# A change to a kernel

A Trainium2 kernel in raw Bass. Each change is traced through the code before it is run; then its result is given, and at the end why.

## The inputs

From the reference program:

~~~python
kernel_name = 'mk_gnn_ffn_d1_gnn_r8_331f6f'
~~~

The reference program's inputs, by name, type and shape:

~~~text
x: float32 [1250, 512]
src: int32 [21250]
dst: int32 [21250]
L0_gnn_W1: float32 [512, 2048]
L0_gnn_b1: float32 [2048]
L0_gnn_W2: float32 [2048, 512]
L0_gnn_b2: float32 [512]
L0_ffn_wg: float32 [512, 16]
L0_ffn_w0: float32 [16, 512, 1024]
L0_ffn_w1: float32 [16, 512, 1024]
L0_ffn_wo: float32 [16, 1024, 512]
~~~

## The kernel

This version passes the check below. Parts that the changes do not touch are left out, as marked.

~~~python
from contextlib import ExitStack
import concourse.bass as bass
from concourse import mybir
F32 = mybir.dt.float32
F32R = mybir.dt.float32r
F16 = mybir.dt.float16
BF16 = mybir.dt.bfloat16
I32 = mybir.dt.int32
ALU = mybir.AluOpType
ACT = mybir.ActivationFunctionType
AX_X = mybir.AxisListType.X
P = 128
GROUP = 64
LN_EPS = 1e-5
NORM_EPS = 1e-12
SLOTS = 224
SB = SLOTS - P
NO_NODE = 1300
def gnn_moe_kernel(nc, x, src, dst, W1, b1, W2, b2, wg, w0, w1, wo, out):
    N, D = x.shape
    H = W1.shape[1]
    NE = src.shape[0]
    X, _, M = w0.shape
    NT = -(-N // P)
    NP = NT * P
    LAST = N - (NT - 1) * P
    KT, HT, MT = D // P, H // P, M // P
    G = D // GROUP
    ET = -(-NE // P)
    EB = ET - P
    EFULL = NE // P - P
    EREST = NE - (NE // P) * P
    W = 16
    PAIR = 2 * W
    NV = NP // W
    NW = NP // PAIR
    U = 4
    SETS = 4
    BATCH = 8
    SPAN = 6
    SLOT_TILE = (0, 1, 1, 2, 2, 3, 3, 4, 5)
    K = len(SLOT_TILE)
    EC = -(-(ET + SPAN) // U) * U
    MAXG = -(-ET // U)
    SPREAD = 256
    HW = NT * W
    LEAD = 24
    WHOLE = -(-(ET - LEAD) // BATCH)
    FETCH = 8
    BMAX = (2 * N + X * SLOTS) // SLOTS
    NIDX = BMAX + 1
    NCH = [(0, 512), (512, 512), (1024, NP - 1024)]
    CCH = [(0, 512), (512, 512), (1024, N - 1024)]
    ZC = 256
    NZ = NP // ZC
    HQ = 2
    HG = HT // HQ
    ROUND = 1.5 * 2 ** 23
    assert NT == 10 and KT == 4 and MT == 8 and 0 < EB <= P and NE > 3 * P
    assert MAXG * U >= ET and HW < SPREAD and P % PAIR == 0 and 2 * WHOLE < NW and NW % FETCH == 0 and EC >= -(-ET // BATCH) * BATCH
    xn_rows = nc.dram_tensor("xn_rows", [N, D + X], F32).ap()
    with ExitStack() as ctx:
        def sb(name, shape, dt=F32):
            return ctx.enter_context(nc.sbuf_tensor(name, shape, dt))
        def sem(name):
            return ctx.enter_context(nc.semaphore(name))
        ARENA = 197632
        arena = ctx.enter_context(nc.sbuf_tensor("arena", [P, ARENA], mybir.dt.uint8))
        arena_base = nc.sbuf_base - ARENA
        def at(name, offset, shape, dt=F32):
            return nc.alloc_sbuf_tensor_at(name, shape, dt, offset=arena_base + offset)
        CT = at("CT", 0, [P, NT, NP])
# ... lines 73 to 93 left out
        erow = at("erow", 75264, [P, 4, P], I32)
        lo_i = at("lo_i", 77312, [P, 2, P], I32)
        hi_i = at("hi_i", 78336, [P, 2, P], I32)
        dl_i = at("dl_i", 79360, [P, 2, P], I32)
        x_in = at("x_in", 84992, [P, NT, D])
        wn_i = at("wn_i", 105472, [P, 2, P], I32)
        lo_f = at("lo_f", 106496, [P, 2, P], F16)
        key_hi = at("key_hi", 107520, [P, 2, P], F16)
# ... lines 102 to 131 left out
        LW = NT * X
        gate = at("gate", 71680, [P, 9, LW])
        btab = at("btab", 79360, [1, 32, X])
        btab2 = at("btab2", 101376, [1, 32, X])
        etab = at("etab", 81408, [P, X, X])
        oh_place = at("oh_place", 90112, [P, 2 * NT, SLOTS], F16)
        oh_block = at("oh_block", 99072, [P, 2 * NT, 32], F16)
        w_r = at("w_r", 0, [P, 3, 2, KT * 512], F32R)
        w_top = w_r.bitcast(BF16)
        w_l = at("w_l", 105472, [P, 3, 2, KT * 512], BF16)
        raw = [at(f"raw{i}", offset, [P, KT * 512])
               for i, offset in enumerate((146432, 154624, 162816, 130048, 138240, 71680))]
        xT_r = at("xT_r", 171008, [P, KT, SLOTS], F32R)
        xT_top = xT_r.bitcast(BF16)
        xT_l = at("xT_l", 85760, [P, KT, SLOTS], BF16)
        hT_r = at("hT_r", 174592, [P, MT, SLOTS], F32R)
        hT_top = hT_r.bitcast(BF16)
        hT_l = at("hT_l", 181760, [P, MT, SLOTS], F32R)
        h_f = at("h_f", 188928, [P, 2, 2, SLOTS])
        sil = at("sil", 92160, [P, 2, 2, SLOTS])
        grow = at("grow", 95744, [P, 2, D + X])
        part_sum = at("part_sum", 51200, [P, 2, D])
        new_sum = at("new_sum", 55296, [P, 2, D])
        z_b = at("z_b", 192512, [P, 2, HQ, ZC], BF16)
        z_f = at("z_f", 194560, [P, 2, ZC])
        assert NZ * ZC == NP and MT * P == 2 * 512 and KT * 512 == (MT // 2) * D
        ident = sb("ident", [P, P])
        minus_half = sb("minus_half", [P, 16])
        ln_sum = sb("ln_sum", [P, NT])
        ln_neg = sb("ln_neg", [P, NT])
        ln_sq = sb("ln_sq", [P, NT])
        ones = sb("ones", [P, P])
        run_table = sb("run_table", [1, NW], I32)
        mv = sb("mv", [P, NT, 2])
        st6 = sb("st6", [P, NT, 6])
        uneven = sb("uneven", [1, 2], I32)
        small = sb("small", [P, 2, NT])
        deg = sb("deg", [P, NT])
        dinv = sb("dinv", [P, NT])
        scl = sb("scl", [P, NT])
        b1c = sb("b1c", [P, HT])
# ... lines 173 to 186 left out
        slotf = sb("slotf", [P, 2, NT])
        tops = sb("tops", [P, 8, NT])
        bidx = sb("bidx", [P, 32])
        block_expert = sb("block_expert", [1, 34], I32)
        bef = sb("bef", [1, 34])
        block_tokens = sb("block_tokens", [1, 32], I32)
        tokens_f = sb("tokens_f", [1, 32])
        over_f = sb("over_f", [1, 32])
        width_f = sb("width_f", [1, 2, 32])
        ends_f = sb("ends_f", [1, 2])
        block_width = sb("block_width", [1, 32], I32)
        part_ends = sb("part_ends", [1, 2], I32)
        claim = sb("claim", [P, 3, 2, NIDX])
        idx_all = sb("idx_all", [P, NIDX, 4], I32)
        credit = sb("credit", [P, 16])
        table_load = sb("table_load", [P, 1])
        held = sb("held", [P, 4])
        idx_now = sb("idx_now", [P, 2], I32)
        idx_sum = sb("idx_sum", [P, 4], I32)
        share = sb("share", [P, 2])
        share_next = sb("share_next", [P, 2])
        ps = ctx.enter_context(nc.psum_tensor("ps", [P, 8, 512], F32))
        consts = sem("consts")
        edge_pad, x_pad = sem("edge_pad"), sem("x_pad")
        ld_edge, ld_x, ld_w1, ld_w2, ld_small = (sem(n) for n in ("ld_edge", "ld_x", "ld_w1", "ld_w2", "ld_small"))
        ld_xre = [sem(f"ld_xre{i}") for i in range(4)]
        dve = sem("dve")
        lo_ready, lo_turned = sem("lo_ready"), sem("lo_turned")
        below_ready, firsts_ps = sem("below_ready"), sem("firsts_ps")
        fits_ready, fits_ps = sem("fits_ready"), sem("fits_ps")
        sel_ready, selected = sem("sel_ready"), sem("selected")
        table_ready = sem("table_ready")
        key_turned, key_taken = sem("key_turned"), sem("key_taken")
        oh_ready = sem("oh_ready")
        any_ready, any_free = sem("any_ready"), sem("any_free")
        ln_summed, ln_negated, ln_squared = (sem(n) for n in ("ln_summed", "ln_negated", "ln_squared"))
        xs_made = sem("xs_made")
# ... lines 224 to 262 left out
        place_ready, slots_ps = sem("place_ready"), sem("slots_ps")
        gates_ready, st_gates, st_x2 = sem("gates_ready"), sem("st_gates"), sem("st_x2")
        idx_ready = sem("idx_ready")
        gath_a, gath_b = sem("gath_a"), sem("gath_b")
        g_trans = sem("g_trans")
        xT_done = sem("xT_done")
        ld_raw = [sem(f"ld_raw{i}") for i in range(6)]
        rounded = [sem(f"rounded{i}") for i in range(6)]
        rested = [sem(f"rested{i}") for i in range(6)]
        xT_round = sem("xT_round")
        wo_used = sem("wo_used")
        g_ps, u_ps = sem("g_ps"), sem("u_ps")
        silu_done = sem("silu_done")
        h_done = sem("h_done")
        h_round = sem("h_round")
        h_split = sem("h_split")
        yb_ps = sem("yb_ps")
        yb_done = sem("yb_done")
        sum_idx, share_taken, share_ready = sem("sum_idx"), sem("share_taken"), sem("share_ready")
        sum_got, sum_put = sem("sum_got"), sem("sum_put")
        HM = M // 2
        def columns(w, half):
            return lambda e: w[bass.ds(e, 1), :, half * HM:(half + 1) * HM].rearrange("o (k p) m -> p (o k) m", p=P)
        def rows(w, half):
            return lambda e: w[bass.ds(e, 1), half * HM:(half + 1) * HM, :].rearrange("o (j p) d -> p (o j) d", p=P)
        W0A, W1A, W0B, W1B, WOA, WOB = range(6)
        PLACE = ((0, 0), (1, 0), (0, 1), (1, 1), (2, 0), (2, 1))
        SOURCE = (columns(w0, 0), columns(w1, 0), columns(w0, 1), columns(w1, 1), rows(wo, 0), rows(wo, 1))
        PAIRS = MT // 2
        NARROW = 64
        FIRST_CONSTS, LOW_CONSTS, SEL_CONSTS, CONSTS = 3, 6, 21, 31
        AHEAD = 3
        DEG_0, ROW_0, COLS_0, TAKE_0, DINV_0, VARIANCES, DEG_1, SCL_0, ROW_1 = 17, 21, 24, 27, 30, 31, 33, 34, 37
        DINV_MADE = (1, 3, 4)
        CHUNK_PAIRS = [(lo + w) // PAIR for lo, w in NCH]
        CHUNK_TILES = [(lo // P, (lo + w) // P) for lo, w in NCH]
        block = ctx.enter_context(nc.Block())
        @block.sync
        def _(sp):
# ... lines 302 to 315 left out
            def load_group(g):
                sp.dma_start(raw1[:, :, :], W1[:, bass.ds(g * (HQ * P), HQ * P)].rearrange("(k p) h -> p k h", p=P)).then_inc(ld_w1, 16)
                sp.dma_start(raw2[:, :, :], W2[bass.ds(g * (HQ * P), HQ * P), :].rearrange("(h p) d -> p h d", p=P)).then_inc(ld_w2, 16)
            sp.wait_ge(xs_ready, NT)
            load_group(0)
# ... lines 321 to 324 left out
            def reload(t):
                n = P if t < NT - 1 else LAST
                sp.dma_start(x_re[0:n, t % 4, :], x[t * P:t * P + n, :]).then_inc(ld_xre[t % 4], 16)
# ... lines 328 to 331 left out
            def load(piece, e):
                sp.dma_start(raw[piece][:, :].rearrange("p (k m) -> p k m", m=512), SOURCE[piece](e)).then_inc(ld_raw[piece], 16)
# ... lines 334 to 352 left out
            def load_down(b):
                own = sp.value_load(block_expert[0:1, bass.ds(b, 1)], min_val=0, max_val=X - 1)
                for piece in (WOA, WOB):
                    sp.wait_ge(rested[piece], b + 1)
                    load(piece, own)
# ... lines 358 to 365 left out
        def _(pool):
# ... lines 367 to 373 left out
            g.memset(ident_h[:, :], 0.0).then_inc(consts, 1)
            pool.wait_ge(consts, 4)
            g.affine_select(out=ident_h[:, :], in_=ident_h[:, :], compare_op=ALU.not_equal, fill=1.0, base=0,
                            pattern=[[-1, P]], channel_multiplier=1).then_inc(consts, 1)
# ... lines 378 to 391 left out
            g.memset(ident[:, :], 0.0).then_inc(consts, 1)
            pool.wait_ge(consts, 25)
            g.affine_select(out=ident[:, :], in_=ident[:, :], compare_op=ALU.not_equal, fill=1.0, base=0,
                            pattern=[[-1, P]], channel_multiplier=1).then_inc(consts, 1)
# ... lines 396 to 400 left out
            g.iota(bidx[:, :], pattern=[[1, 32]], base=0, channel_multiplier=0,
                   allow_small_or_imprecise_dtypes=True).then_inc(consts, 1)
            pool.wait_ge(consts, CONSTS)
            g.affine_select(out=valid[:, :], in_=valid[:, :], compare_op=ALU.is_ge, fill=0.0, base=N - 1,
                            pattern=[[-P, NT]], channel_multiplier=-1).then_inc(consts, 1)
            def rsqrt(n, where, value, width):
                pool.wait_ge(rsqrt_in, n)
                g.tensor_tensor(where, value, minus_half[:, 0:width], ALU.pow).then_inc(rsqrt_out, 1)
            g.iota(tok[:, :], pattern=[[P, NT]], base=1, channel_multiplier=1,
# ... lines 410 to 413 left out
            g.memset(upper_h[:, :], 1.0).then_inc(consts, 1)
            pool.wait_ge(consts, CONSTS + 5)
            g.affine_select(out=upper_h[:, :], in_=upper_h[:, :], compare_op=ALU.is_ge, fill=0.0, base=-1,
                            pattern=[[1, P]], channel_multiplier=-1).then_inc(consts, 1)
            g.tensor_tensor(tok[:, :], tok[:, :], valid[:, :], ALU.mult).then_inc(consts, 1)
            g.memset(claim[:, :, :, :], 0.0).then_inc(consts, 1)
            g.memset(share_next[:, :], 0.0).then_inc(consts, 1)
            pool.wait_ge(consts, CONSTS + 9)
            def rsqrt_degrees(q):
                a, b = CHUNK_TILES[q]
                rsqrt(DINV_MADE[q], dinv[:, a:b], deg[:, a:b], b - a)
# ... lines 425 to 427 left out
            rsqrt_degrees(2)
            pool.wait_ge(agg_ps, KT * len(NCH))
            g.memset(yacc[:, :, :], 0.0).then_inc(yacc_zero, 1)
            for t in range(NT):
                rsqrt(t + 5, pow_out[:, t % 2, :], pow_in[:, t % 2, :], G + 1)
            rsqrt(NT + 5, pow_out[:, :, G], pow_in[:, :, G], 2)
            def hold(c):
                g.tensor_tensor(held[:, c:c + 1], ones[:, 0:1], ones[:, 0:1], ALU.mult)
            def rows_at(table, idx, a):
                n = P if a == 0 else SB
                return dict(in_=table, out_offset=None, in_offset=bass.IndirectOffsetOnAxis(ap=idx[0:n, a:a + 1], axis=0))
            def fetch(b):
                pool.wait_ge(g_trans, b + 1)
                g.tensor_copy(idx_now[:, :], idx_all[:, bass.ds(b, 1), 0:2].rearrange("p o c -> p (o c)")).then_inc(idx_ready, 1)
                pool.wait_ge(idx_ready, b + 1)
                hold(0)
                g.indirect_dma_start(out=grow[:, 0, :], **rows_at(xn_rows, idx_now, 0)).then_inc(gath_a, 16)
                g.indirect_dma_start(out=grow[0:SB, 1, :], **rows_at(xn_rows, idx_now, 1)).then_inc(gath_b, 16)
            def take_share(b):
                own = pool.value_load(block_expert[0:1, bass.ds(b, 1)], min_val=0, max_val=X - 1)
                pool.wait_ge(g_trans, b + 2)
                g.tensor_copy(share_next[:, 0:1], grow[:, 0, bass.ds(own + D, 1)]).then_inc(share_taken, 1)
                g.tensor_copy(share_next[0:SB, 1:2], grow[0:SB, 1, bass.ds(own + D, 1)]).then_inc(share_taken, 1)
                pool.wait_ge(share_taken, b * 2 + 2)
            def use_share(b):
                g.tensor_copy(share[:, :], share_next[:, :]).then_inc(share_ready, 1)
            def fetch_sums(b):
                g.tensor_copy(idx_sum[:, :], idx_all[:, bass.ds(b, 1), :].rearrange("p o c -> p (o c)")).then_inc(sum_idx, 1)
                pool.wait_ge(sum_idx, b + 1)
                hold(1)
                g.indirect_dma_start(out=part_sum[:, 0, :], **rows_at(out, idx_sum, 0)).then_inc(sum_got, 16)
                g.indirect_dma_start(out=part_sum[0:SB, 1, :], **rows_at(out, idx_sum, 1)).then_inc(sum_got, 16)
            def put_sums(b):
                for a, n in ((0, P), (1, SB)):
                    pool.wait_ge(yb_done, b * 2 + 3 + a)
                    hold(2 + a)
                    g.indirect_dma_start(out=out, out_offset=bass.IndirectOffsetOnAxis(ap=idx_sum[0:n, 2 + a:3 + a], axis=0),
                                         in_=new_sum[0:n, a, :], in_offset=None, bounds_check=N - 1, oob_is_err=False).then_inc(sum_put, 16)
            pool.wait_ge(slots_ready, 1)
            pool.wait_ge(st_xn[0], 16 * (NT // 2))
            pool.wait_ge(st_xn[1], 16 * (NT // 2))
            pool.wait_ge(st_gates, 32)
            fetch(0)
            pool.wait_ge(st_x2, 16 * NT)
            pool.wait_ge(slots_ready, 2)
            fetch_sums(0)
            pool.wait_ge(blocks_ready, 1)
            last_block = pool.value_load(block_expert[0:1, 32:33], min_val=X - 1, max_val=BMAX - 1)
            take_share(0)
            use_share(0)
            fetch(1)
            with pool.Fori(0, last_block) as b:
                take_share(b + 1)
                fetch(b + 2)
                put_sums(b)
                use_share(b + 1)
                pool.wait_ge(sum_put, b * 32 + 32)
                fetch_sums(b + 1)
            put_sums(last_block)
        @block.scalar
        def _(act):
            s = nc.scalar
            def add_row(t):
                if t >= 2:
                    act.wait_ge(ln_summed, t - 1)
                s.activation(junk[:, t % 2, :], x_in[:, t, :], ACT.Copy, accum_out=ln_sum[:, t:t + 1]).then_inc(ln_summed, 1)
            def negate():
                act.wait_ge(ln_summed, NT)
                s.activation(ln_neg[:, :], ln_sum[:, :], ACT.Copy, scale=-1.0 / D).then_inc(ln_negated, 1)
                act.wait_ge(ln_negated, 1)
            def square(t):
                if t >= 2:
                    act.wait_ge(ln_squared, t - 1)
                s.activation(junk[:, t % 2, :], x_in[:, t, :], ACT.Square, bias=ln_neg[:, t:t + 1],
                             accum_out=ln_sq[:, t:t + 1]).then_inc(ln_squared, 1)
            def round_xs(t):
                act.wait_ge(xs_made, t + 1)
                s.activation(xs_r[:, t, :], xs_f[:, t % 2, :], ACT.Copy).then_inc(xs_round, 1)
            EARLY = 4
# ... lines 507 to 513 left out
            with act.If(is_uneven == 1):
                with act.Fori(0, NV) as w:
                    act.wait_ge(any_built, w + 1)
                    s.activation(CT[:, :, bass.ds(w * W, W)], ps[:, 4, 0:HW].rearrange("p (a n) -> p a n", a=NT),
                                 ACT.Copy).then_inc(any_taken, 1)
                for t in range(EARLY, NT):
# ... lines 520 to 537 left out
            def round_w1(g):
                act.wait_ge(ld_w1, g * 16 + 16)
                act.wait_ge(z_ps, g * (NZ * HQ) + 1)
                s.activation(W1_r[:, :, :], raw1[:, :, :], ACT.Copy).then_inc(w1_round, 1)
            def round_w2(g):
                act.wait_ge(ld_w2, g * 16 + 16)
                act.wait_ge(y_ps, g * NT + 1)
                s.activation(W2_r[:, :, :], raw2[:, :, :], ACT.Copy).then_inc(w2_round, 1)
# ... lines 546 to 553 left out
            def take_b1(g):
                s.activation(b1_now[:, :], b1c[:, bass.ds(g * HQ, HQ)], ACT.Copy).then_inc(b1_taken, 1)
                act.wait_ge(b1_taken, g + 1)
            def hidden(g, c):
                for h in range(HQ):
                    n = g * (NZ * HQ) + (c * HQ + h)
                    act.wait_ge(z_done, n + 1)
                    act.wait_ge(z_ps, n + 2)
                    s.activation(z_f[:, h, :], ps[:, 4 + (c * HQ + h) % 4, 0:ZC], ACT.Relu,
                                 bias=b1_now[:, h:h + 1]).then_inc(z_relu, 1)
                    act.wait_ge(z_relu, n + 1)
                    s.activation(z_r[:, c % 2, h, :], z_f[:, h, :], ACT.Copy).then_inc(z_round, 1)
# ... lines 566 to 573 left out
            def round_weights(piece, n):
                act.wait_ge(ld_raw[piece], n * 16)
                m, half = PLACE[piece]
                s.activation(w_r[:, m, half, :], raw[piece][:, :], ACT.Copy).then_inc(rounded[piece], 1)
            def round_y(c):
                for t in (2 * c, 2 * c + 1):
                    act.wait_ge(y_done, (HG - 1) * NT + t + 2)
                    s.activation(y_r[:, t, :], yacc[:, t, :], ACT.Copy, scale=dinv[:, t:t + 1]).then_inc(y_round, 1)
# ... lines 582 to 600 left out
            act.wait_ge(blocks_ready, 1)
            last_block = act.value_load(block_expert[0:1, 32:33], min_val=X - 1, max_val=BMAX - 1)
            def take_xT(b):
                act.wait_ge(g_trans, b + 2)
                s.activation(xT_r[:, :, 0:P], ps[:, 0, :].rearrange("p (k n) -> p k n", k=KT), ACT.Copy)
                s.activation(xT_r[:, :, P:SLOTS], ps[:, 1, 0:KT * SB].rearrange("p (k n) -> p k n", k=KT), ACT.Copy).then_inc(xT_round, 1)
            def gate(b, p):
                act.wait_ge(g_ps, b * PAIRS + p + 1)
                s.activation(sil[:, p % 2, :, :], ps[:, 2 + p % 2, 0:2 * SLOTS].rearrange("p (j n) -> p j n", j=2),
                             ACT.Silu).then_inc(silu_done, 1)
            def round_hidden(b, p):
                act.wait_ge(h_done, b * PAIRS + p + 3)
                s.activation(hT_r[:, 2 * p:2 * p + 2, :], h_f[:, p % 2, :, :], ACT.Copy).then_inc(h_round, 1)
            def expert(b, last):
                gate(b, 0)
                act.wait_ge(wo_used, b + 1)
                round_weights(WOA, b + 1)
                round_hidden(b, 0)
                gate(b, 1)
                act.wait_ge(yb_ps, b + 1)
                round_weights(WOB, b + 1)
                round_hidden(b, 1)
                for p, piece in ((2, W0A), (3, W1A)):
                    gate(b, p)
                    if not last:
                        act.wait_ge(u_ps, b * PAIRS + PAIRS // 2)
                        round_weights(piece, b + 2)
                    round_hidden(b, p)
                if not last:
                    take_xT(b + 1)
                    act.wait_ge(u_ps, b * PAIRS + PAIRS)
                    for piece in (W0B, W1B):
                        round_weights(piece, b + 2)
            take_xT(0)
            s.activation(table_load[:, 0:1], dinv[:, 0:1], ACT.Silu)
            with act.Fori(0, last_block) as b:
                expert(b, False)
            expert(last_block, True)
            act.wait_ge(sum_put, last_block * 32 + 32)
            s.activation(table_load[:, 0:1], dinv[:, 0:1], ACT.Copy)
        @block.vector
        def _(v):
            V = nc.vector
            steps = [0]
            def then(ins):
                steps[0] += 1
                ins.then_inc(dve, 1)
                v.wait_ge(dve, steps[0])
            V.memset(x_in[:, NT - 1, :], 0.0).then_inc(x_pad, 1)
            V.memset(st6[:, :, :], 0.0).then_inc(h_done, 2)
            for j, (free, n) in enumerate(((any_free, 1), (any_taken, 1), (g_trans, 1), (yb_done, 2),
                                            (y_done, 1), (wo_used, 1), (yb_ps, 1), (rested[WOA], 1), (rested[WOB], 1), (z_ps, 1), (z_done, 2), (y_ps, 1))):
                V.memset(credit[:, j:j + 1], 0.0).then_inc(free, n)
            v.wait_ge(ld_edge, 16 * (6 if EREST else 4))
            src_i, dst_i = erow[:, 0:2, :], erow[:, 2:4, :]
            for q in range(2):
                then(V.tensor_reduce(tops_of[:, q:q + 1], erow[:, 2 + q, :], AX_X, ALU.max))
            v.wait_ge(consts, FIRST_CONSTS)
            for q in range(2):
                last = V.tensor_scalar(below[:, q, :], wlo[:, :], tops_of[:, q:q + 1], None, ALU.is_gt)
            last.then_inc(below_ready, 1)
            then(V.tensor_scalar(lo_i[:, :, :], src_i, P - 1, None, ALU.bitwise_and))
            V.tensor_scalar(lo_f[:, :, :], lo_i[:, :, :], 1.0, None, ALU.add).then_inc(lo_ready, 1)
            v.wait_ge(firsts_ps, 1)
            firsts = ps[:, 1, 0:NW]
            for q in range(2):
                last = V.tensor_scalar(pos[:, q, :], firsts, -1.0, jcol[:, q:q + 1], ALU.mult, ALU.add)
            then(last)
            V.tensor_scalar(wn_i[:, :, :], dst_i, 4, None, ALU.arith_shift_right)
            V.tensor_scalar(dl_i[:, :, :], dst_i, W - 1, None, ALU.bitwise_and)
            then(V.tensor_scalar(hi_i[:, :, :], src_i, 7, 4, ALU.arith_shift_right, ALU.logical_shift_left))
            V.tensor_scalar(key_hi[:, :, :], wn_i[:, :, :], float(SPREAD), None, ALU.mult)
            V.scalar_tensor_tensor(key_lo[:, :, :], hi_i[:, :, :], 1.0, dl_i[:, :, :], ALU.add, ALU.add)
            v.wait_ge(consts, SEL_CONSTS)
# ... lines 675 to 680 left out
            def low_tiles(begin, end):
                for j in range(begin, min(end, ET), BATCH):
                    V.tensor_tensor(oh_lo[:, j:j + BATCH, :].rearrange("p j (n o) -> p j n o", o=2),
                                    iota_h[:, 0:P].rearrange("p (n o) -> p n o", o=2).unsqueeze(1).broadcast_to([P, BATCH, P // 2, 2]),
                                    twice(lo_c[:, j:j + BATCH, :], P), ALU.is_equal)
            def one_hots(into, keys):
                n = keys.shape[1]
                return V.tensor_tensor(into.rearrange("p j (n o) -> p j n o", o=2),
                                       iota_h[:, :].rearrange("p (n o) -> p n o", o=2).unsqueeze(1).broadcast_to([P, n, HW // 2, 2]),
                                       twice(keys, HW), ALU.is_equal)
            def pair_one_hots(w):
                one_hots(slots[:, w % SETS, :, :], kw[:, w * K:(w + 1) * K, :]).then_inc(oh_ready, 1)
# ... lines 693 to 711 left out
            def copy_degrees(q):
                lo, w = NCH[q]
                v.wait_ge(deg_ps, q + 1)
                V.tensor_copy(deg_row[0:1, lo:lo + w], ps[0:1, 6 + q % 2, 0:w]).then_inc(deg_rows, 1)
            def take_degrees(q):
                a, b = CHUNK_TILES[q]
                v.wait_ge(deg_cols, q + 1)
                V.tensor_scalar(deg[:, a:b], ps[:, 6 + q % 2, 0:b - a], 1.0, None, ALU.max).then_inc(rsqrt_in, 1)
            def variances():
                v.wait_ge(ln_squared, NT)
                V.tensor_scalar(small[:, 1, :], ln_sq[:, :], 1.0 / D, LN_EPS, ALU.mult, ALU.add).then_inc(rsqrt_in, 1)
            def make_scl(q):
                a, b = CHUNK_TILES[q]
                v.wait_ge(rsqrt_out, max(DINV_MADE[q], 2))
                V.tensor_tensor(scl[:, a:b], dinv[:, a:b], small[:, 0, a:b], ALU.mult).then_inc(scl_ready, 1)
            def take_dinv(q):
                lo, w = NCH[q]
                v.wait_ge(dinv_ps, q + 1)
                V.tensor_copy(dinv_row[:, lo:lo + w], ps[:, 6 + q % 2, 0:w]).then_inc(dinv_rows, 1)
            def make_xs(t):
                q = next(q for q, (a, b) in enumerate(CHUNK_TILES) if a <= t < b)
                v.wait_ge(scl_ready, q + 1)
                if t >= 2:
                    v.wait_ge(xs_ready, t - 1)
                V.tensor_scalar(xs_f[:, t % 2, :], x_in[:, t, :], ln_neg[:, t:t + 1], scl[:, t:t + 1], ALU.add,
                                ALU.mult).then_inc(xs_made, 1)
            def split_xs(t):
                v.wait_ge(xs_round, t + 1)
                V.tensor_tensor(xs_l[:, t, :], xs_f[:, t % 2, :], xs_r[:, t, :].bitcast(F32), ALU.subtract).then_inc(xs_ready, 1)
# ... lines 741 to 758 left out
            with v.Else():
# ... lines 760 to 764 left out
                with v.Fori(0, NV) as w:
                    with v.Fori(0, MAXG) as i:
                        n = w * MAXG + i
                        v.wait_ge(any_free, n + 1)
                        V.tensor_scalar(kw_any[:, :, :], key_c[:, bass.ds(i * U, U)].unsqueeze(2).broadcast_to([P, U, 2]),
                                        woff[:, bass.ds(w, 1)], None, ALU.subtract).then_inc(any_ready, 1)
                        v.wait_ge(any_ready, n * 2 + 1)
                        one_hots(slots[:, 0, 0:U, :], kw_any[:, :, :]).then_inc(any_ready, 1)
# ... lines 773 to 805 left out
            def rest_w1(g):
                v.wait_ge(w1_round, g + 1)
                V.tensor_copy(W1_b[:, :, :], raw1[:, :, :])
                V.tensor_tensor(W1_l[:, :, :], raw1[:, :, :], W1_r[:, :, :].bitcast(F32), ALU.subtract).then_inc(w1_rest, 1)
            def rest_w2(g):
                v.wait_ge(w2_round, g + 1)
                V.tensor_tensor(W2_l[:, :, :], raw2[:, :, :], W2_r[:, :, :].bitcast(F32), ALU.subtract).then_inc(w2_rest, 1)
# ... lines 813 to 816 left out
            def scale(n):
                m, lo, w = places[n]
                v.wait_ge(agg_ps, n + 1)
                if n >= 2:
                    v.wait_ge(agg_done, n - 1)
                V.tensor_tensor(agg_f[:, n % 2, 0:w], ps[:, n % 8, 0:w], dinv_row[:, lo:lo + w],
                                ALU.mult).then_inc(agg_scaled, 1)
# ... lines 824 to 832 left out
            def hidden(g, c):
                for h in range(HQ):
                    n = g * (NZ * HQ) + (c * HQ + h)
                    v.wait_ge(z_relu, n + 1)
                    V.tensor_copy(z_b[:, c % 2, h, :], z_f[:, h, :])
                    v.wait_ge(z_round, n + 1)
                    V.tensor_tensor(z_l[:, c % 2, h, :], z_f[:, h, :], z_r[:, c % 2, h, :].bitcast(F32),
                                    ALU.subtract).then_inc(z_done, 1)
            def add_up(g, c):
                if c == 0:
                    v.wait_ge(yacc_zero, 1)
                for t in (2 * c, 2 * c + 1):
                    v.wait_ge(y_ps, g * NT + (t + 2))
                    V.tensor_tensor(yacc[:, t, :], ps[:, t % 4, :], yacc[:, t, :], ALU.add).then_inc(y_done, 1)
                    if isinstance(g, int):
                        v.wait_ge(y_round, t + 1)
                        V.scalar_tensor_tensor(y_l[:, t, :], yacc[:, t, :], dinv[:, t:t + 1], y_r[:, t, :].bitcast(F32),
                                               ALU.mult, ALU.subtract).then_inc(y_split, 1)
# ... lines 851 to 864 left out
            def take_z(t):
                v.wait_ge(o_ps, t + 1)
                V.scalar_tensor_tensor(zn[:, t % 2, :], ps[:, 4 + t % 3, :], dinv[:, t:t + 1], b2b[:, :], ALU.mult,
                                       ALU.add).then_inc(o_read, 1)
            def make_xn(t):
                if t >= 2:
                    v.wait_ge(st_xn[t % 2], 16 * (t // 2))
                    v.wait_ge(xnT_ps, t - 1)
                V.tensor_scalar(xn2[:, t % 2, :], xt[:, t, :], mv[:, t, 0:1], pow_out[:, t % 2, G:G + 1], ALU.subtract,
                                ALU.mult).then_inc(xn_done, 1)
            def statistics(t):
                then(V.bn_stats(st6[:, t, :], xt[:, t, :]))
                then(V.bn_aggr(mv[:, t, :], st6[:, t, :]))
                return V.tensor_scalar(pow_in[:, t % 2, G:G + 1], mv[:, t, 1:2], LN_EPS, None, ALU.add)
            V.memset(pow_in[:, :, :], 1.0)
            take_z(0)
            for t in range(NT):
# ... lines 882 to 884 left out
                then(V.tensor_reduce(pow_in[:, t % 2, 0:G], sq[:, t % 2, :].rearrange("p (g f) -> p g f", g=G), AX_X, ALU.add))
                V.tensor_scalar(pow_in[:, t % 2, 0:G], pow_in[:, t % 2, 0:G], NORM_EPS ** 2, None, ALU.max).then_inc(rsqrt_in, 1)
                if t + 1 < NT:
                    take_z(t + 1)
# ... lines 889 to 900 left out
            def rest_weights(piece, n):
                m, half = PLACE[piece]
                v.wait_ge(rounded[piece], n)
                V.tensor_tensor(w_l[:, m, half, :], raw[piece][:, :], w_r[:, m, half, :].bitcast(F32),
                                ALU.subtract).then_inc(rested[piece], 1)
# ... lines 906 to 936 left out
            def to_whole(out, value, tmp):
                then(V.tensor_scalar(tmp, value, ROUND, None, ALU.add))
                then(V.tensor_scalar(out, tmp, -ROUND, None, ALU.add))
# ... lines 940 to 978 left out
            then(V.tensor_scalar(bef[0:1, 0:32], bef[0:1, 0:32], -1.0, float(X), ALU.mult, ALU.add))
            then(V.tensor_scalar(bef[0:1, 0:32], bef[0:1, 0:32], float(X - 1), None, ALU.min))
            then(V.tensor_reduce(bef[0:1, 33:34], rt[0:1, 5, :], AX_X, ALU.max))
            then(V.tensor_scalar(bef[0:1, 32:33], bef[0:1, 33:34], -1.0, None, ALU.add))
            V.tensor_copy(block_expert[0:1, :], bef[0:1, :]).then_inc(blocks_ready, 1)
            then(V.scalar_tensor_tensor(rt[0:1, 6, :], rt[0:1, 4, :], float(SLOTS), rt[0:1, 0, :], ALU.mult, ALU.add))
# ... lines 985 to 988 left out
            V.tensor_scalar(width_f[0:1, 0, :], tokens_f[0:1, :], 0.5, 0.25, ALU.mult, ALU.add)
            then(V.tensor_scalar(over_f[0:1, :], tokens_f[0:1, :], float(P), None, ALU.is_gt))
            then(V.scalar_tensor_tensor(over_f[0:1, :], bidx[0:1, :], bef[0:1, 33:34], over_f[0:1, :], ALU.subtract, ALU.mult))
            then(V.tensor_reduce(ends_f[0:1, 0:1], over_f[0:1, :], AX_X, ALU.min))
            then(V.tensor_scalar(ends_f[0:1, 0:1], ends_f[0:1, 0:1], bef[0:1, 33:34], None, ALU.add))
            V.tensor_copy(part_ends[0:1, :], ends_f[0:1, :])
            then(V.tensor_scalar(width_f[0:1, 1, :], width_f[0:1, 0, :], ROUND, None, ALU.add))
            then(V.tensor_scalar(width_f[0:1, 0, :], width_f[0:1, 1, :], -ROUND, 2.0, ALU.add, ALU.mult))
            then(V.tensor_scalar(width_f[0:1, 0, :], width_f[0:1, 0, :], float(NARROW), float(SLOTS), ALU.max, ALU.min))
            V.tensor_copy(block_width[0:1, :], width_f[0:1, 0, :]).then_inc(tokens_known, 1)
            def take_xT(b):
                v.wait_ge(xT_round, b + 1)
                V.tensor_tensor(xT_l[:, :, 0:P], ps[:, 0, :].rearrange("p (k n) -> p k n", k=KT),
                                xT_r[:, :, 0:P].bitcast(F32), ALU.subtract)
                V.tensor_tensor(xT_l[:, :, P:SLOTS], ps[:, 1, 0:KT * SB].rearrange("p (k n) -> p k n", k=KT),
                                xT_r[:, :, P:SLOTS].bitcast(F32), ALU.subtract).then_inc(xT_done, 1)
            take_xT(0)
            for piece in (W0B, W1B):
                rest_weights(piece, 1)
            v.wait_ge(blocks_ready, 1)
            last_block = v.value_load(block_expert[0:1, 32:33], min_val=X - 1, max_val=BMAX - 1)
            def gated(b, p):
                v.wait_ge(u_ps, b * PAIRS + p + 1)
                v.wait_ge(silu_done, b * PAIRS + p + 1)
                V.tensor_tensor(h_f[:, p % 2, :, :], ps[:, 4 + p % 2, 0:2 * SLOTS].rearrange("p (j n) -> p j n", j=2),
                                sil[:, p % 2, :, :], ALU.mult).then_inc(h_done, 1)
            def rest_hidden(b, p):
                v.wait_ge(h_done, b * PAIRS + p + 3)
                v.wait_ge(h_round, b * PAIRS + p + 1)
                V.tensor_tensor(hT_l[:, 2 * p:2 * p + 2, :], h_f[:, p % 2, :, :], hT_r[:, 2 * p:2 * p + 2, :].bitcast(F32),
                                ALU.subtract).then_inc(h_split, 1)
            def expert(b, last):
                for p, piece in enumerate((WOA, WOB, W0A, W1A)):
                    gated(b, p)
                    if piece in (WOA, WOB):
                        rest_weights(piece, b + 1)
                    elif not last:
                        rest_weights(piece, b + 2)
                    rest_hidden(b, p)
                if not last:
                    take_xT(b + 1)
                    for piece in (W0B, W1B):
                        rest_weights(piece, b + 2)
                v.wait_ge(yb_ps, b + 2)
                v.wait_ge(share_ready, b + 1)
                v.wait_ge(sum_got, b * 32 + 32)
                for a, n in ((0, P), (1, SB)):
                    V.scalar_tensor_tensor(new_sum[0:n, a, :], ps[0:n, 6 + a, :], share[0:n, a:a + 1], part_sum[0:n, a, :],
                                           ALU.mult, ALU.add).then_inc(yb_done, 1)
            with v.Fori(0, last_block) as b:
                expert(b, False)
            expert(last_block, True)
        @block.tensor
        def _(pe):
            T = nc.tensor
            pe.wait_ge(consts, FIRST_CONSTS)
            pe.wait_ge(below_ready, 1)
            for q in range(2):
                last = T.matmul(ps[:, 1, 0:NW], ones_h[:, :], below[:, q, :], start=q == 0, stop=q == 1)
            last.then_inc(firsts_ps, 1)
            pe.wait_ge(consts, LOW_CONSTS)
            pe.wait_ge(lo_ready, 1)
            for q in range(2):
                last = T.matmul(ps[:, 0, q * P:(q + 1) * P], lo_f[:, q, :], ident_h[:, :], start=True, stop=True)
            last.then_inc(lo_turned, 1)
            pe.wait_ge(sel_ready, 1)
            pe.wait_ge(consts, SEL_CONSTS)
            T.matmul(ps[:, 2, 0:NW * K], ones_h[0:1, :], slot_base[0:1, :, :].rearrange("p w i -> p (w i)"), start=True, stop=False)
            for q in range(2):
                for key in (key_hi, key_lo):
                    last = T.matmul(ps[:, 2, 0:NW * K], key[:, q, :], sel[:, q, :, :].rearrange("p w i -> p (w i)"),
                                    start=False, stop=q == 1 and key is key_lo)
            last.then_inc(selected, 1)
            pe.wait_ge(fits_ready, 1)
# ... lines 1063 to 1067 left out
            def degrees(q, weights, counts):
                lo, w = NCH[q]
                if q == 2:
                    pe.wait_ge(dinv_rows, 1)
                for k in range(NT):
                    last = T.matmul(ps[:, 6 + q % 2, 0:w], weights[:, :], counts[:, k, lo:lo + w], start=k == 0, stop=k == NT - 1)
                last.then_inc(deg_ps, 1)
            def turn_degrees(q):
                pe.wait_ge(deg_rows, q + 1)
                for t in range(*CHUNK_TILES[q]):
                    last = T.matmul(ps[:, 6 + q % 2, t % 4:t % 4 + 1], deg_row[0:1, t * P:(t + 1) * P], ones[0:1, 0:1],
                                    start=True, stop=True)
                last.then_inc(deg_cols, 1)
            def spread_dinv(q):
                pe.wait_ge(rsqrt_out, DINV_MADE[q])
                a, b = CHUNK_TILES[q]
                for t in range(a, b):
                    last = T.matmul(ps[:, 6 + q % 2, (t - a) * P:(t - a + 1) * P], dinv[:, t:t + 1].broadcast_to([P, P]), ident[:, :],
                                    start=True, stop=True)
                last.then_inc(dinv_ps, 1)
# ... lines 1088 to 1104 left out
            with pe.If(is_uneven == 1):
# ... lines 1106 to 1110 left out
                with pe.Fori(0, NV) as w:
# ... lines 1112 to 1115 left out
                    with pe.Fori(0, MAXG) as i:
# ... lines 1117 to 1120 left out
                        last.then_inc(any_free, 1)
                    T.matmul(ps[:, 4, 0:HW], oh_lo[:, EC - 1, :], iota_h[:, :], start=False, stop=True).then_inc(any_built, 1)
                pe.wait_ge(any_taken, NV + 1)
                for q in range(len(NCH)):
# ... lines 1125 to 1131 left out
            with pe.If(is_uneven == 0):
                for w in range(NW):
# ... lines 1134 to 1149 left out
                    T.matmul(both.rearrange("p (b m) -> p b m", b=2)[:, :, hi * W:(hi + 1) * W], ident_h[:, :],
                             ident_h[:, lo:lo + PAIR].rearrange("p (b n) -> p b n", b=2), start=False, stop=True).then_inc(c_built, 1)
                    if w == DEG_0:
                        pe.wait_ge(ct_done, CHUNK_PAIRS[0])
# ... lines 1154 to 1162 left out
                def last_degrees(k):
                    if k == 0:
                        pe.wait_ge(ct_done, NW)
                        degrees(2, ones_r, CTr)
                    if k == 1:
                        turn_degrees(2)
                    if k == 4:
                        spread_dinv(1)
                    if k == 5:
                        spread_dinv(2)
                aggregate_in((xs_r, xs_l), CTr, lambda part: part, last_degrees)
            def layer_1(g, c):
                nodes = slice(c * ZC, (c + 1) * ZC)
                for h in range(HQ):
                    cols = slice(h * P, (h + 1) * P)
                    for k in range(KT):
                        T.matmul(ps[:, 4 + (c * HQ + h) % 4, 0:ZC], W1_r[:, k, cols], agg_r[:, k, nodes], start=k == 0, stop=False)
                    for k in range(KT):
                        for w, a in ((W1_b, agg_l), (W1_l, agg_b)):
                            last = T.matmul(ps[:, 4 + (c * HQ + h) % 4, 0:ZC], w[:, k, cols], a[:, k, nodes],
                                            start=False, stop=k == KT - 1 and w is W1_l)
                    last.then_inc(z_ps, 1)
# ... lines 1185 to 1197 left out
            def both_layers(g):
                pe.wait_ge(w1_rest, g + 1)
                layer_1(g, 0)
                for c in range(1, NZ):
                    layer_1(g, c)
                    if c == 1:
                        pe.wait_ge(w2_rest, g + 1)
                        pe.wait_ge(agg_done, len(NCH) * KT)
                    layer_2(g, c - 1)
                layer_2(g, NZ - 1)
# ... lines 1208 to 1210 left out
            def turn_xn(t):
                pe.wait_ge(xn_done, t + 1)
                for k in range(KT):
                    last = T.transpose(ps[:, 2 + t % 2, k * P:(k + 1) * P], xn2[:, t % 2, k * P:(k + 1) * P], ident[:, :])
                last.then_inc(xnT_ps, 1)
            def logits(t):
                pe.wait_ge(xnT_done, t + 1)
                for k in range(KT):
                    last = T.matmul(ps[:, 7, t * X:(t + 1) * X], xnT[:, t % 2, k * P:(k + 1) * P], wgs[:, k, :],
                                    start=k == 0, stop=k == KT - 1)
                last.then_inc(gate_ps, 1)
# ... lines 1222 to 1256 left out
            T.matmul(ps[:, 6, 0:(NT + 1) * X].rearrange("p (t e) -> p t e", e=X), ones_h[:, :],
                     routed[:, LW:LW + X].unsqueeze(1).broadcast_to([P, NT + 1, X]), start=False, stop=True).then_inc(rank_ps, 1)
            for j in range(2 * NT):
                pe.wait_ge(place_ready, j + 1)
# ... lines 1261 to 1263 left out
            def turn_rows(b):
                pe.wait_ge(gath_a, b * 16 + 16)
                for k in range(KT):
                    T.transpose(ps[:, 0, k * P:(k + 1) * P], grow[:, 0, k * P:(k + 1) * P], ident[:, :])
                pe.wait_ge(gath_b, b * 16 + 16)
                for k in range(KT):
                    last = T.transpose(ps[:, 1, k * SB:(k + 1) * SB], grow[0:SB, 1, k * P:(k + 1) * P], ident[0:SB, 0:SB])
                last.then_inc(g_trans, 1)
# ... lines 1272 to 1274 left out
            def expert(b, n_parts):
                width = pe.value_load(block_width[0:1, bass.ds(b, 1)], min_val=NARROW, max_val=SLOTS)
                T.move_shape([wide, every_other], [[(1, width)], [(2, width)]])
                pe.wait_ge(xT_done, b + 1)
                for p in range(PAIRS):
                    half = p // (PAIRS // 2)
                    if p % (PAIRS // 2) == 0:
                        for piece in ((W0A, W1A), (W0B, W1B))[half]:
                            pe.wait_ge(rested[piece], b + 1)
                    pe.wait_ge(h_done, b * PAIRS + p + 1)
                    for mat, bank, done in ((0, 2, g_ps), (1, 4, u_ps)):
                        into = lambda j: ps[:, bank + p % 2, j * SLOTS:(j + 1) * SLOTS]
                        first_col = lambda j, k: k * HM + (2 * p + j) * P % HM
                        for j in range(2):
                            for k in range(KT):
                                lo = first_col(j, k)
                                T.matmul(into(j), w_r[:, mat, half, lo:lo + P], xT_r[:, k, :],
                                         start=j == 0 and k == 0, stop=False)
                        for j in range(2):
                            for k in range(KT):
                                lo = first_col(j, k)
                                T.matmul(into(j).shape_from_register(wide), w_top[:, mat, half, 2 * lo + 1:2 * (lo + P):2],
                                         xT_l[:, k, :].shape_from_register(wide), start=False, stop=False)
                                last = T.matmul(into(j).shape_from_register(wide), w_l[:, mat, half, lo:lo + P],
                                                xT_top[:, k, 1:2 * SLOTS:2].shape_from_register(every_other),
                                                start=False, stop=j == 1 and k == KT - 1)
                        last.then_inc(done, 1)
                turn_rows(b + 1)
                pe.wait_ge(yb_done, b * 2 + 2)
                parts = ((6, 0, P), (7, P, SB))[:n_parts]
                for p in range(PAIRS):
                    half = p // (PAIRS // 2)
                    if p % (PAIRS // 2) == 0:
                        pe.wait_ge(rested[(WOA, WOB)[half]], b + 2)
                    pe.wait_ge(h_split, b * PAIRS + p + 1)
                    pair = [(m, slice(m % (MT // 2) * D, (m % (MT // 2) + 1) * D)) for m in (2 * p, 2 * p + 1)]
                    for bank, lo, n in parts:
                        for m, cols in pair:
                            T.matmul(ps[0:n, bank, :], hT_r[:, m, lo:lo + n], w_r[:, 2, half, cols], start=m == 0, stop=False)
                            T.matmul(ps[0:n, bank, :], hT_l[:, m, lo:lo + n], w_r[:, 2, half, cols], start=False, stop=False)
                    for bank, lo, n in parts:
                        for m, cols in pair:
                            last = T.matmul(ps[0:n, bank, :], hT_top[:, m, 2 * lo + 1:2 * (lo + n):2], w_l[:, 2, half, cols],
                                            start=False, stop=m == MT - 1)
                    if p == PAIRS // 2 - 1:
                        last.then_inc(wo_used, 1)
                last.then_inc(yb_ps, 1)
# ... lines 1322 to 1327 left out
INPUTS = ["x", "src", "dst", "L0_gnn_W1", "L0_gnn_b1", "L0_gnn_W2", "L0_gnn_b2",
          "L0_ffn_wg", "L0_ffn_w0", "L0_ffn_w1", "L0_ffn_wo"]
def kernel(**inputs):
# ... lines 1331 to 1335 left out
    for name in INPUTS:
        a = np.ascontiguousarray(inputs[name])
        arrays[f"in_{name}"] = a
        args.append(nc.dram_tensor(f"in_{name}", a.shape, mybir.dt.from_np(a.dtype), kind="ExternalInput").ap())
    out = nc.dram_tensor("out", arrays["in_x"].shape, F32, kind="ExternalOutput").ap()
# ... lines 1341 to 1344 left out
~~~

## The check

Each version is built for the chip and then run in the instruction-level simulator with its race detector on. The run must end, and the outputs must be finite and agree with the reference within bounds. A version can fail by a data race, a semaphore race, a deadlock, NaN or inf, wrong values, a read of memory that it has not written, or a refusal by the build. The simulator fills memory that was never written with NaN and refuses most reads of bytes that still belong to an earlier tile.

## Change 1, to the kernel above

~~~diff
--- before.py
+++ after.py
@@ -150,8 +150,7 @@
         h_f = at("h_f", 188928, [P, 2, 2, SLOTS])
         sil = at("sil", 92160, [P, 2, 2, SLOTS])
         grow = at("grow", 95744, [P, 2, D + X])
-        part_sum = at("part_sum", 51200, [P, 2, D])
-        new_sum = at("new_sum", 55296, [P, 2, D])
+        rows_out = at("rows_out", 55296, [P, 2, D])
         z_b = at("z_b", 192512, [P, 2, HQ, ZC], BF16)
         z_f = at("z_f", 194560, [P, 2, ZC])
         assert NZ * ZC == NP and MT * P == 2 * 512 and KT * 512 == (MT // 2) * D
@@ -202,7 +201,7 @@
         table_load = sb("table_load", [P, 1])
         held = sb("held", [P, 4])
         idx_now = sb("idx_now", [P, 2], I32)
-        idx_sum = sb("idx_sum", [P, 4], I32)
+        idx_put = sb("idx_put", [P, 2], I32)
         share = sb("share", [P, 2])
         share_next = sb("share_next", [P, 2])
         ps = ctx.enter_context(nc.psum_tensor("ps", [P, 8, 512], F32))
@@ -278,8 +277,8 @@
         h_split = sem("h_split")
         yb_ps = sem("yb_ps")
         yb_done = sem("yb_done")
-        sum_idx, share_taken, share_ready = sem("sum_idx"), sem("share_taken"), sem("share_ready")
-        sum_got, sum_put = sem("sum_got"), sem("sum_put")
+        put_idx, share_taken, share_ready = sem("put_idx"), sem("share_taken"), sem("share_ready")
+        rows_put = sem("rows_put")
         HM = M // 2
         def columns(w, half):
             return lambda e: w[bass.ds(e, 1), :, half * HM:(half + 1) * HM].rearrange("o (k p) m -> p (o k) m", p=P)
@@ -451,18 +450,15 @@
                 pool.wait_ge(share_taken, b * 2 + 2)
             def use_share(b):
                 g.tensor_copy(share[:, :], share_next[:, :]).then_inc(share_ready, 1)
-            def fetch_sums(b):
-                g.tensor_copy(idx_sum[:, :], idx_all[:, bass.ds(b, 1), :].rearrange("p o c -> p (o c)")).then_inc(sum_idx, 1)
-                pool.wait_ge(sum_idx, b + 1)
-                hold(1)
-                g.indirect_dma_start(out=part_sum[:, 0, :], **rows_at(out, idx_sum, 0)).then_inc(sum_got, 16)
-                g.indirect_dma_start(out=part_sum[0:SB, 1, :], **rows_at(out, idx_sum, 1)).then_inc(sum_got, 16)
-            def put_sums(b):
+            def add_rows(b):
+                g.tensor_copy(idx_put[:, :], idx_all[:, bass.ds(b, 1), 2:4].rearrange("p o c -> p (o c)")).then_inc(put_idx, 1)
+                pool.wait_ge(put_idx, b + 1)
                 for a, n in ((0, P), (1, SB)):
                     pool.wait_ge(yb_done, b * 2 + 3 + a)
-                    hold(2 + a)
-                    g.indirect_dma_start(out=out, out_offset=bass.IndirectOffsetOnAxis(ap=idx_sum[0:n, 2 + a:3 + a], axis=0),
-                                         in_=new_sum[0:n, a, :], in_offset=None, bounds_check=N - 1, oob_is_err=False).then_inc(sum_put, 16)
+                    hold(1 + a)
+                    g.indirect_dma_start(out=out, out_offset=bass.IndirectOffsetOnAxis(ap=idx_put[0:n, a:a + 1], axis=0),
+                                         in_=rows_out[0:n, a, :], in_offset=None, bounds_check=N - 1, oob_is_err=False,
+                                         compute_op=ALU.add).then_inc(rows_put, 16)
             pool.wait_ge(slots_ready, 1)
             pool.wait_ge(st_xn[0], 16 * (NT // 2))
             pool.wait_ge(st_xn[1], 16 * (NT // 2))
@@ -470,7 +466,6 @@
             fetch(0)
             pool.wait_ge(st_x2, 16 * NT)
             pool.wait_ge(slots_ready, 2)
-            fetch_sums(0)
             pool.wait_ge(blocks_ready, 1)
             last_block = pool.value_load(block_expert[0:1, 32:33], min_val=X - 1, max_val=BMAX - 1)
             take_share(0)
@@ -479,11 +474,10 @@
             with pool.Fori(0, last_block) as b:
                 take_share(b + 1)
                 fetch(b + 2)
-                put_sums(b)
+                add_rows(b)
+                pool.wait_ge(rows_put, b * 32 + 32)
                 use_share(b + 1)
-                pool.wait_ge(sum_put, b * 32 + 32)
-                fetch_sums(b + 1)
-            put_sums(last_block)
+            add_rows(last_block)
         @block.scalar
         def _(act):
             s = nc.scalar
@@ -636,7 +630,7 @@
             with act.Fori(0, last_block) as b:
                 expert(b, False)
             expert(last_block, True)
-            act.wait_ge(sum_put, last_block * 32 + 32)
+            act.wait_ge(rows_put, last_block * 32 + 32)
             s.activation(table_load[:, 0:1], dinv[:, 0:1], ACT.Copy)
         @block.vector
         def _(v):
@@ -1031,10 +1025,8 @@
                         rest_weights(piece, b + 2)
                 v.wait_ge(yb_ps, b + 2)
                 v.wait_ge(share_ready, b + 1)
-                v.wait_ge(sum_got, b * 32 + 32)
                 for a, n in ((0, P), (1, SB)):
-                    V.scalar_tensor_tensor(new_sum[0:n, a, :], ps[0:n, 6 + a, :], share[0:n, a:a + 1], part_sum[0:n, a, :],
-                                           ALU.mult, ALU.add).then_inc(yb_done, 1)
+                    V.tensor_scalar(rows_out[0:n, a, :], ps[0:n, 6 + a, :], share[0:n, a:a + 1], None, ALU.mult).then_inc(yb_done, 1)
             with v.Fori(0, last_block) as b:
                 expert(b, False)
             expert(last_block, True)
~~~

### Trace

1. The diff, hunk by hunk.
- Arena: `part_sum` (51200) and `new_sum` (55296) go; `rows_out` takes 55296 with shape [P, 2, D].
- `idx_sum` [P, 4] I32 becomes `idx_put` [P, 2] I32.
- Semaphores `sum_idx`, `sum_got`, `sum_put` go; `put_idx`, `rows_put` arrive.
- Pool: `fetch_sums` and `put_sums` become `add_rows`, an indirect DMA into `out` with `compute_op=ALU.add`; `held` columns are now 1 and 2.
- Pool prologue: `fetch_sums(0)` goes.
- Pool loop: `add_rows(b)`, the wait on `rows_put`, then `use_share(b + 1)`.
- Scalar: the final wait names `rows_put`.
- Vector: the wait on `sum_got` goes; `tensor_scalar` writes `rows_out` from banks 6 and 7 times `share`.

2. Space and names. `rows_out` is 2 * 512 * 4 = 4096 bytes, 55296 to 59392, the bytes of `new_sum`. `idx_put` shrinks from 16 to 8 bytes per partition. D = 512 because KT == 4. The shown hunks replace every shown use of the old names. No growth.

3. Operands. `V.tensor_scalar(rows_out[0:n, a, :], ps[0:n, 6 + a, :], share[0:n, a:a + 1], None, ALU.mult)` has one PSUM tensor, one SBUF pointer scalar and an SBUF output, which VectorE may take. Partition 0 starts all of them. The accumulating DMA is issued from Pool with F32 on both sides; the Trainium skill's DMA page ties accumulation to SWDGE, which is Pool's path, so the queue is legal.

4. Does each add find initialized data in `out`? The old path read `out` after `pool.wait_ge(st_x2, 16 * NT)`. That wait stays in the prologue, ahead of any `add_rows`. All ten stores of the base rows have landed, so the add reads finished values.

5. Is `idx_put` filled before use? `tensor_copy` takes columns 2:4 of `idx_all` and increments `put_idx`; `pool.wait_ge(put_idx, b + 1)` follows. b = 0 needs 1 and gets 1; b = 1 needs 2; the final block L needs L + 1 after L + 1 copies. The slices `idx_put[0:n, a:a + 1]` match the former columns 2 and 3. `idx_all` is guarded by `slots_ready` 2, kept in the prologue.

6. Can the next copy overwrite `idx_put` or the next add overlap an old one? In the loop `pool.wait_ge(rows_put, b * 32 + 32)` follows `add_rows(b)`. Block 0 produces 32 and the wait is 32; block 1 produces 64 and the wait is 64; after block L - 1 the wait is 32L. The last `add_rows(L)` thus starts after every earlier add landed. This matters since a node can occur in two experts' blocks, and the skill's DMA page warns that overlapping accumulates lose additions. Across blocks the full-count wait closes it.

7. Can two adds inside one block touch one row? The a = 0 and a = 1 DMAs are both in flight. A block serves a single `block_expert` entry, and the 224 slots hold distinct nodes of that expert. The replaced read-then-overwrite form also needs this: a repeated node would have lost one of its sums. Empty slots carry an index above N - 1, and `bounds_check=N - 1, oob_is_err=False` drops them. The lines filling the columns are left out; the old stores already issued two unordered writes through the same indices, so the write footprints are unchanged and the added reads have the same footprints.

8. Could VectorE overwrite `rows_out` while the previous DMA reads it? The removed `sum_got` wait used to imply `sum_put`. What carries it now? VectorE for block b waits `share_ready` at b + 1. Increments: `use_share(0)` gives 1; iteration b gives b + 2, after the `rows_put` wait for block b. For block 1 VectorE needs 2, made in iteration 0 after `rows_put` reached 32. For L it needs L + 1, made after 32L. The moved line replaces the lost wait exactly.

9. Does `use_share(b + 1)` overwrite `share` too early? `yb_done` starts at 2; block 0's two results make it 4. `add_rows(0)` waits 3 then 4, so both reads of `share` are done before the copy. Middle block b: the waits are 2b + 3 and 2b + 4, reached only by block b's results. Each half of `rows_out` is also complete before its DMA.

10. Could removing `fetch_sums(b + 1)` expose `share_next`? Now `use_share(b + 1)` reads it, and the next iteration's `take_share(b + 2)` writes it after a `g_trans` wait, with no completion wait between. Both are Pool copies, and core k handles the same 16 partitions in each; the skill's GPSIMD page has a core start its share of the next instruction only after finishing its share of this one. The read of each partition precedes the write by the same core, so it is ordered. The prologue keeps `fetch(1)` between the pair.

11. What of the RAW side? `take_share` still waits `share_taken` at b * 2 + 2 before `use_share`, with `add_rows` between. The two `held` columns are written only by Pool, per partition and per core, and read by none of the lines printed.

12. Is there a cycle? Iteration 0: Pool waits `g_trans` 3, made by the PE's `turn_rows(1)` in expert 0, which needs only the prologue's `fetch(1)`. Pool then waits `yb_done` 4; VectorE needs `yb_ps` 2 and `share_ready` 1, both available without it. PE expert 1 waits `yb_done` 4, also made. The moved `use_share(1)` is needed only by VectorE's block 1 tail. `turn_rows(L + 1)` uses `fetch(L + 1)`, still issued in iteration L - 1. No cycle.

13. First write of `rows_out` against earlier arena users: `share_ready` 1 comes after the prologue's waits on `st_xn`, `st_gates`, `st_x2` and `slots_ready`, and `yb_ps` carries the PE's earlier reads. The removed `sum_got` added only the DMAs into `part_sum`, which no longer exist.

14. End and values. ScalarE waits 32L + 32, and exactly 32(L + 1) arrive, so the last add has landed. The sum is out + y * share, as before, with at most a rounding difference.

15. Weighing. The riskiest new access is the accumulating read and write of `out`; `rows_put` at b * 32 + 32 closes it between blocks, and distinct rows close it within one. `rows_out` reuse is closed by the moved `use_share`. What remains is how the two in-block adds are judged, whose index construction is partly unseen. The forecast is a pass.

Verdict before the run: it passes the check (chance of passing: 83 in 100).

### Result

The version failed with a data race.

~~~text
RaceCondition: Single-core race (core 0)
WRITE(share_next) without proper synchronization with prior op READ(share_next) which is Pool instruction #85, but this WRITE is only synchronized with Pool instructions through #80.
Prior Instruction I-562 :  PL TensorCopy wait:S[rows_put]>=R[Pool_tmp_559] out=[dt.float32@share_set:[[2, 128], [1, 2]]] in=[dt.float32@share_next_set:[[2, 128], [1, 2]]]  update:S[share_ready]++1
Current Instruction I-494 :  PL TensorCopy out=[dt.float32@share_next_set:[[2, 128], [1, 1]]] in=[dt.float32@grow_129_set:R[Pool_tmp_499][[1056, 128], [1, 1]]]  update:S[share_taken]++1
~~~

## Why change 1 failed

Another version passed the same check. Against the failing version:

~~~diff
--- before.py
+++ after.py
@@ -450,12 +450,14 @@
                 pool.wait_ge(share_taken, b * 2 + 2)
             def use_share(b):
                 g.tensor_copy(share[:, :], share_next[:, :]).then_inc(share_ready, 1)
-            def add_rows(b):
+            def aim(b):
                 g.tensor_copy(idx_put[:, :], idx_all[:, bass.ds(b, 1), 2:4].rearrange("p o c -> p (o c)")).then_inc(put_idx, 1)
                 pool.wait_ge(put_idx, b + 1)
+                hold(1)
+            def add_rows(b):
                 for a, n in ((0, P), (1, SB)):
                     pool.wait_ge(yb_done, b * 2 + 3 + a)
-                    hold(1 + a)
+                    hold(2 + a)
                     g.indirect_dma_start(out=out, out_offset=bass.IndirectOffsetOnAxis(ap=idx_put[0:n, a:a + 1], axis=0),
                                          in_=rows_out[0:n, a, :], in_offset=None, bounds_check=N - 1, oob_is_err=False,
                                          compute_op=ALU.add).then_inc(rows_put, 16)
@@ -466,6 +468,7 @@
             fetch(0)
             pool.wait_ge(st_x2, 16 * NT)
             pool.wait_ge(slots_ready, 2)
+            aim(0)
             pool.wait_ge(blocks_ready, 1)
             last_block = pool.value_load(block_expert[0:1, 32:33], min_val=X - 1, max_val=BMAX - 1)
             take_share(0)
@@ -475,8 +478,9 @@
                 take_share(b + 1)
                 fetch(b + 2)
                 add_rows(b)
+                use_share(b + 1)
                 pool.wait_ge(rows_put, b * 32 + 32)
-                use_share(b + 1)
+                aim(b + 1)
             add_rows(last_block)
         @block.scalar
         def _(act):
@@ -1025,6 +1029,7 @@
                         rest_weights(piece, b + 2)
                 v.wait_ge(yb_ps, b + 2)
                 v.wait_ge(share_ready, b + 1)
+                v.wait_ge(put_idx, b + 1)
                 for a, n in ((0, P), (1, SB)):
                     V.tensor_scalar(rows_out[0:n, a, :], ps[0:n, 6 + a, :], share[0:n, a:a + 1], None, ALU.mult).then_inc(yb_done, 1)
             with v.Fori(0, last_block) as b:
~~~

The message names I-562, `g.tensor_copy(share[:, :], share_next[:, :])`, as the earlier read, and I-494, the first copy of `take_share`, as the later write. In the failing loop `use_share(b + 1)` is the last Pool instruction of a trip. The next trip runs `take_share(b + 2)`, whose only wait ahead of its copies is `g_trans` at b + 4. That comes from `turn_rows(b + 2)`, before VectorE's block b + 1 tail needs `share_ready` b + 2, so it does not imply that the copy finished. `rows_put` precedes the copy. The last Pool copy waited on was likely `idx_put`'s: five instructions (two holds, two DMAs, `use_share`) match #80 to #85.

The rule comes from the message: the checker wants Pool-to-Pool reuse ordered by a completion wait or an explicit drain.

The original had one: `fetch_sums(b + 1)` followed `use_share(b + 1)` and waited on `sum_idx`. The repair restores it with `aim(b + 1)` and its `put_idx` wait; `aim(0)` keeps the count. With `use_share` back before the `rows_put` wait, VectorE's `put_idx` wait guards `rows_out`.

Both copies start at partition 0, so by the Trainium skill's GPSIMD page one core does both accesses to a partition, in order. That page and the message disagree: only the checker objects, and the repair satisfies it. No chip run was made.

The trace in hindsight. Step 10 went wrong. It found the exact pair, noted "with no completion wait between", and closed it with "The read of each partition precedes the write by the same core, so it is ordered." That argument holds for the chip by the GPSIMD page, but the forecast was about a check with a race detector, and it was assumed without checking that the detector credits per-core Pool order.

The printed code hinted otherwise. `take_share` ends in a wait on `share_taken` before `use_share` reads the same partitions, and `fetch` waits on `idx_ready` after its own copy. Step 10 itself saw that the prologue has `fetch(1)` between the pair, and it asked whether removing `fetch_sums(b + 1)` exposes `share_next`, but did not name what that call had supplied in the loop: the `sum_idx` wait after `use_share`.

Steps 6 and 8 recount correctly. Step 15 named the accumulating DMA as the riskiest access. The repaired version keeps both in-block adds in flight and passes the check.

To carry over. When a removed or moved Pool helper held a completion wait after another Pool copy, check that Pool still waits for that copy or a later Pool copy, or has an explicit drain, before the copied-from buffer is rewritten in the next trip. The race detector can object even where both accesses fall on the same Q7 core.
